# A change to a kernel

A Trainium2 kernel in raw Bass. Each change is traced through the code before it is run; then its result is given, and at the end why.

## The inputs

From the reference program:

~~~python
kernel_name = 'mk_seq_preln_d1_jaxref_r8_d210f3'
~~~

The reference program's inputs, by name, type and shape:

~~~text
L0_attn_hidden_states: float32 [8, 256, 256]
L0_attn_freqs_cis: float32 [256, 32]
L0_attn_Wq: float32 [256, 3072]
L0_attn_Wkv_a: float32 [256, 128]
L0_attn_kv_gamma: float32 [64]
L0_attn_kv_beta: float32 [64]
L0_attn_Wkv_b: float32 [64, 4096]
L0_attn_Wout: float32 [2048, 256]
L0_ffn_gate_w: float32 [256, 8]
L0_ffn_w_gate: float32 [8, 256, 176]
L0_ffn_w_up: float32 [8, 256, 176]
L0_ffn_w_down: float32 [8, 176, 256]
L0_ffn_sw_gate: float32 [256, 352]
L0_ffn_sw_up: float32 [256, 352]
L0_ffn_sw_down: float32 [352, 256]
~~~

## The kernel

This version passes the check below. Parts that the changes do not touch are left out, as marked.

~~~python
from contextlib import ExitStack
import concourse.bass as bass
from concourse import mybir
F32 = mybir.dt.float32
F32R = mybir.dt.float32r
I32 = mybir.dt.int32
ALU = mybir.AluOpType
ACT = mybir.ActivationFunctionType
AX = mybir.AxisListType
P = 128
B, S, D = 8, 256, 256
NT = S // P
# ... lines 13 to 20 left out
HS = 2 * H
ES = -(-HS // P)
# ... lines 23 to 25 left out
TOP = 2
# ... lines 27 to 32 left out
TILES = TOP * B * S // P + E - 1
# ... lines 34 to 36 left out
FIRST = 4
# ... lines 38 to 43 left out
class Events:
    def __init__(self, nc, ctx):
# ... lines 46 to 68 left out
        self.gu_full, self.silu_done, self.unit_done, self.uhi_done, self.ulo_done, self.down_done, self.acc_done = map(
            sem, ("gu_full", "silu_done", "unit_done", "uhi_done", "ulo_done", "down_done", "acc_done"))
# ... lines 71 to 76 left out
        self.gathered = [sem(f"gathered{b}") for b in range(B)]
# ... lines 78 to 84 left out
class Layer:
    def __init__(self, nc, ctx):
# ... lines 87 to 102 left out
        shapes = {"mgu": [P, KD, E, 2, H], "sgu": [P, 2 * KD, HS], "sd": [P, ES, D]}
# ... lines 104 to 109 left out
        self.before = sb("before", [P, P], F32R)
# ... lines 111 to 130 left out
        self.x2 = sb("x2", [P, B, NT, D])
        self.slots = sb("slots", [P, B, TOP, NT], I32)
        self.weight = sb("weight", [P, B, NT, E])
# ... lines 134 to 157 left out
def products(nc):
    def three(out, pairs, start=True, stop=True, skip=False):
        last = None
        terms = [t for sh, sl, mh, ml in pairs for t in ((sh, mh), (sh, ml), (sl, mh))]
        for n, (stat, mov) in enumerate(terms):
# ... lines 163 to 167 left out
    ev, three = L.events, products(nc)
# ... lines 169 to 192 left out
def prepare_act(nc, L, act):
    ev = L.events
    copy = lambda out, src: nc.scalar.activation(out, src, ACT.Copy)
    def prep_normal(b):
# ... lines 197 to 199 left out
        for j in range(NT):
            last = nc.scalar.activation(L.xhat_a[:, j, :], L.x2[:, b, j, :], ACT.Identity, scale=L.rstd_a[:, j:j + 1], bias=L.off_a[:, j:j + 1])
# ... lines 202 to 213 left out
def chains(nc, L, dve):
    vec, bn = nc.vector, L.bn
    def minus_hi(lo, src, hi):
        return vec.tensor_tensor(lo, src, hi.bitcast(F32), ALU.subtract)
    def step(ins, carry=False):
        L.steps += 1
        ins.then_inc(L.events.dve_step, 1)
        dve.wait_ge(L.events.dve_step, L.steps)
        if carry:
            vec.memset(L.carrier[:, :], 0.0)
    def moments(src, mean, var, done):
        for j in range(NT):
            last = vec.bn_stats(bn[:, j, :], src(j))
        step(last, carry=True)
# ... lines 228 to 230 left out
        vec.tensor_scalar(mean[:, :, 0], mean[:, :, 0], -1.0, None, ALU.mult)
        vec.tensor_scalar(var[:, :], mean[:, :, 1], EPS, None, ALU.add).then_inc(done, 1)
    return step, moments, minus_hi
def prepare_dve(nc, L, dve):
    ev, vec = L.events, nc.vector
    step, moments, minus_hi = chains(nc, L, dve)
    kp, krot = L.kp, L.krot
    def prep_moments(b):
# ... lines 239 to 241 left out
        moments(lambda j: L.x2[:, b, j, :], L.mean_a, L.var_a, ev.vara_done)
# ... lines 243 to 250 left out
    def prep_rot(b):
# ... lines 252 to 256 left out
        for n, (x, trig) in enumerate(((evens, L.kcos), (odds, L.ksin), (evens, L.ksin), (odds, L.kcos))):
            last = vec.tensor_tensor(krot[:, n, :, :], x, trig[:, :, :], ALU.mult)
        last.then_inc(ev.kr_done, 1)
    def prep_kn(b):
# ... lines 261 to 264 left out
        for j in range(NT):
            last = vec.tensor_scalar(kp[:, j, 0:RANK], L.kv_spot(b)[:, j * P:j * P + RANK], L.rstd_k[:, j:j + 1], L.off_k[:, j:j + 1],
                                     ALU.mult, ALU.add)
# ... lines 268 to 272 left out
def rounding(nc, L):
    gp, one = nc.gpsimd, L.one
    def hi_of(hi, src):
# ... lines 276 to 278 left out
        return gp.tensor_tensor(hi, src, ones.to_broadcast(list(src.shape)), ALU.mult)
    return hi_of
def prepare_pool(nc, L, pool):
    ev, gp, hi_of = L.events, nc.gpsimd, rounding(nc, L)
    kp, krot = L.kp, L.krot
    def power(var, mean, rstd, off, ready, free, part, done, b):
# ... lines 285 to 289 left out
        gp.tensor_tensor(off[:, :], mean[:, :, 0], rstd[:, :], ALU.mult).then_inc(done, 1)
# ... lines 291 to 294 left out
    def prep_kp(b):
# ... lines 296 to 299 left out
        gp.tensor_tensor(kp[:, :, RANK + HR:P], krot[:, 2, :, :], krot[:, 3, :, :], ALU.add)
# ... lines 301 to 303 left out
        gp.tensor_tensor(lat, lat, wide(L.gamma), ALU.mult).then_inc(ev.kp_part, 1)
        pool.wait_ge(ev.kp_part, b + 1)
        gp.tensor_tensor(lat, lat, wide(L.beta), ALU.add).then_inc(ev.kp_done, 1)
# ... lines 307 to 315 left out
def expert_parts(L, d):
# ... lines 317 to 328 left out
    loads, splits = shared_down(P, 0, ES - 1)
    short = shared_down(HS - (ES - 1) * P, ES - 1, ES)
    parts = [shared(d["sw_gate"], 0), shared(d["sw_up"], 1), (loads + short[0], splits + short[1])]
    for e in (0, HALF):
        parts += [expert(src, g, k, e) for g, src in enumerate((d["w_gate"], d["w_up"])) for k in range(KD)]
# ... lines 334 to 355 left out
def weights(nc, L, d):
    with ExitStack() as ctx:
# ... lines 358 to 385 left out
        with nc.Block() as block:
            @block.sync
            def _(sp):
# ... lines 389 to 391 left out
                def load_x(b):
                    sp.dma_start(L.x2[:, b, :, :], d["x"][b, :, :].rearrange("(j p) m -> p j m", p=P)).then_inc(ev.in_loaded[b], 16)
# ... lines 394 to 409 left out
                for n, (loads, _) in enumerate(L.parts[0:PARTS]):
# ... lines 411 to 449 left out
            def _(pe):
# ... lines 451 to 455 left out
                for n, trig in enumerate((cos4, sin4)):
# ... lines 457 to 494 left out
            def _(dve):
# ... lines 496 to 501 left out
                def step(ins):
                    nonlocal steps
                    steps += 1
                    ins.then_inc(angle_step, 1)
                    dve.wait_ge(angle_step, steps)
# ... lines 507 to 510 left out
                step(nc.vector.tensor_scalar(tu, th, 1.0 / two_pi, to_round, ALU.mult, ALU.add))
                step(nc.vector.tensor_scalar(tu, tu, -to_round, None, ALU.add))
                step(nc.vector.scalar_tensor_tensor(an, tu, -first, th, ALU.mult, ALU.add))
                step(nc.vector.scalar_tensor_tensor(an, tu, -second, an, ALU.mult, ALU.add))
                step(nc.vector.scalar_tensor_tensor(an, tu, -(two_pi - first - second), an, ALU.mult, ALU.add))
                nc.vector.tensor_scalar(an, an, 3.1415925, -3.1415925, ALU.min, ALU.max).then_inc(angle_done, 1)
                dve.wait_ge(angle_done, 1)
                step(nc.vector.scalar_tensor_tensor(tu, an, -1.0, an, ALU.mult, ALU.min))
                nc.vector.tensor_scalar(tu, tu, two_pi / 4, None, ALU.add).then_inc(cos_angle, 1)
                dve.wait_ge(trig_turned, 1)
                even, odd = slice(RANK, RANK + HR), slice(RANK + HR, RANK + DR)
                nc.vector.tensor_scalar(L.qcos[RANK:P, :], L.ps_q[RANK:P, 0, :], SCALE, None, ALU.mult)
                nc.vector.tensor_scalar(L.qsin[even, :], L.ps_m[even, 0, :], -SCALE, None, ALU.mult)
                nc.vector.tensor_scalar(L.qsin[odd, :], L.ps_m[odd, 0, :], SCALE, None, ALU.mult)
# ... lines 525 to 577 left out
            def _(pool):
# ... lines 579 to 588 left out
                for count, stride, base, down in ((E, ROOM, 0, 0), (ROOM // P, P, 0, 0), (TILES, 1, 0, 0), (1, 1, 0, 1), (TILES, P, TOP * TOKENS, 1),
# ... lines 590 to 598 left out
                for g, loaded in enumerate(heads_in):
# ... lines 600 to 611 left out
def loop(nc, L, d):
    ev = L.events
    with ExitStack() as ctx:
# ... lines 615 to 617 left out
        ys = nc.dram_tensor("routed_out", (TOP * TOKENS + TILES * P, D), F32, kind="Internal").ap()
# ... lines 619 to 636 left out
        choice = sb("choice", [P, TOP, NT, E])
        where = sb("where", [P, NT, E])
        row_f = sb("row_f", [P, TOP, NT])
# ... lines 640 to 670 left out
        room = TOP * NT * D
        got = [t[:, :, :, :, :].rearrange("p k e g h -> p (k e g h)").bitcast(F32)[:, n * room:(n + 1) * room].rearrange("p (k j m) -> p k j m", k=TOP, j=NT)
# ... lines 673 to 680 left out
        def gu_spot(n):
            return (L.ps_q, L.ps_s[1])[(n - (n >= ES * FIRST) * ES * FIRST) % 2]
# ... lines 683 to 695 left out
        def _(sp):
# ... lines 697 to 700 left out
            def load_turned(b):
# ... lines 702 to 705 left out
                else:
                    sp.wait_ge(ev.gu_full, ES * (b - 5))
# ... lines 708 to 718 left out
            def store_out(b):
                sp.wait_ge(ev.fin_done, b + 1)
                sp.dma_start(d["out"][b, :, :].rearrange(by_token, p=P), L.x2[:, b, :, :]).then_inc(ev.out_stored, 16)
# ... lines 722 to 725 left out
            def gather(b):
                sp.dma_start(got[b][:, :, :, :].rearrange("p k j m -> p (k j) m"),
                             ys[b * TOP * S:(b + 1) * TOP * S, :].rearrange("(n p) m -> p n m", p=P)).then_inc(ev.gathered[b], 16)
            clear()
            for g in range(PAIRS + NP):
# ... lines 731 to 739 left out
                if g == PAIRS:
                    for b in range(2, FIRST):
# ... lines 742 to 744 left out
            for j in range(TILES):
                load_rows(j)
                if j >= 4 and FIRST <= j < B:
# ... lines 748 to 756 left out
        def _(pe):
# ... lines 758 to 836 left out
            def rank(b):
                pe.wait_ge(ev.masks_done, b + 1)
                for n, (terms, at) in enumerate((([(L.before, 0)], 0), ([(L.ones, 0), (L.before, 1)], 1), ([(L.ones, 0), (L.ones, 1)], 2))):
                    for m, (stat, j) in enumerate(terms):
                        last = nc.tensor.matmul(misc[:, 0, at * E:(at + 1) * E], stat[:, :], both[:, j, :], start=m == 0, stop=m == len(terms) - 1)
                last.then_inc(ev.rank_full, 1)
            def gate_up(b, m):
                n = ES * b + m
# ... lines 845 to 851 left out
                elif n == ES * FIRST:
# ... lines 853 to 862 left out
            def down(b, m):
                n = ES * b + m
# ... lines 865 to 867 left out
                if m == 0 and b >= 1:
                    pe.wait_ge(ev.acc_done, b)
                rows = chunk_rows(m)
                for j in range(NT):
                    last = three(ps_d[:, j, :], [(u_hi[n % 3][0:rows, tile(j)], u_lo[n % 3][0:rows, tile(j)],
                                                       L.sd_hi[0:rows, m, :], L.sd_lo[0:rows, m, :])],
                                 start=m == 0 and j == 0, stop=m == ES - 1, skip=True)
# ... lines 875 to 990 left out
            last = ES * B - 1
            for n in range(ES * FIRST, ES * B + 2):
                if n <= last:
                    if n == ES * FIRST + 1:
                        pe.wait_ge(ev.y_done, TILES)
                    gate_up(*divmod(n, ES))
                if n >= ES * FIRST + 2:
                    down(*divmod(n - 2, ES))
        @block.scalar
        def _(act):
# ... lines 1001 to 1037 left out
            def normal_f(b):
# ... lines 1039 to 1044 left out
                for j in range(NT):
                    last = nc.scalar.activation(xhat_of[b][:, j, 0:D], L.x2[:, b, j, :], ACT.Identity, scale=rstd_f[:, j:j + 1], bias=off_f[:, j:j + 1])
# ... lines 1047 to 1059 left out
            def silu(b, m):
                n = ES * b + m
# ... lines 1062 to 1066 left out
            def unit_hi(b, m):
                n = ES * b + m
# ... lines 1069 to 1164 left out
            for b in range(FIRST, B):
                for m in range(ES):
# ... lines 1167 to 1169 left out
        def _(dve):
# ... lines 1171 to 1174 left out
            def query_cos(g):
# ... lines 1176 to 1178 left out
                vec.tensor_tensor(qf[g % 2][:, :, :], L.ps_q[:, :, :], L.qcos[:, :].unsqueeze(1).to_broadcast([P, 2, S]),
                                  ALU.mult).then_inc(ev.qcos_done, 1)
# ... lines 1181 to 1199 left out
            def attended(g):
# ... lines 1201 to 1204 left out
                vec.tensor_tensor(on[g % 2][:, :], L.ps_o[:, 0, :], norm[:, :], ALU.mult).then_inc(ev.on_done, 1)
            def residual(b):
                dve.wait_ge(ev.out_done, NP * (b + 1))
                vec.tensor_tensor(L.x2[:, b, :, :], L.ps_y[:, :, :], L.x2[:, b, :, :], ALU.add).then_inc(ev.x2_done, 1)
            def moments_f(b):
# ... lines 1210 to 1212 left out
                moments(lambda j: L.x2[:, b, j, :], mean_f, var_f, ev.varf_done)
# ... lines 1214 to 1220 left out
            def masks(b):
                dve.wait_ge(ev.gate_exp_done, b + 1)
                step(vec.reciprocal(einv[:, :], esum[:, :]))
                step(vec.tensor_tensor(score[:, :, 0:E], eprob[:, :, :], einv[:, :].unsqueeze(2).to_broadcast([P, NT, E]), ALU.mult), carry=True)
                for j in range(NT):
                    last = vec.max(L.weight[:, b, j, :], score[:, j, 0:E])
                step(last)
                vec.tensor_copy(first[:, :, 0:1], L.weight[:, b, :, 0:1])
                step(vec.tensor_tensor(L.weight[:, b, :, TOP:E], L.weight[:, b, :, TOP:E],
                                       L.sentinel[:, 0:E - TOP].unsqueeze(1).to_broadcast([P, NT, E - TOP]), ALU.min), carry=True)
                for j in range(NT):
                    vec.match_replace(rest1[:, j, :], first[:, j, :], score[:, j, :], 2.0)
                    last = vec.match_replace(rest2[:, j, :], L.weight[:, b, j, :], score[:, j, :], 2.0)
# ... lines 1234 to 1237 left out
            def places(b):
                dve.wait_ge(ev.rank_full, b + 1)
                got_rank = misc[:, 0, 0:3 * E].rearrange("p (n e) -> p n e", n=3)
                step(vec.tensor_tensor(where[:, :, :], got_rank[:, 0:NT, :], L.base[:, :].unsqueeze(1).to_broadcast([P, NT, E]), ALU.add))
                vec.tensor_tensor(L.base[:, :], got_rank[:, NT, :], L.base[:, :], ALU.add)
                dve.wait_ge(ev.masks_done, b + 1)
                for k in range(TOP):
                    last = vec.tensor_tensor(choice[:, k, :, :], choice[:, k, :, :], where[:, :, :], ALU.mult)
                step(last)
                step(vec.tensor_reduce(row_f[:, :, :], choice[:, :, :, :], AX.X, ALU.add))
                vec.tensor_copy(L.slots[:, b, :, :], row_f[:, :, :]).then_inc(ev.slots_done, 1)
                vec.tensor_copy(xhat_of[b][:, :, D + 1], row_f[:, 0, :]).then_inc(ev.tags_done, 1)
            def tokens(b):
                if b == B - 1:
                    dve.wait_ge(ev.cleared, 16)
                elif b >= 1:
                    dve.wait_ge(ev.scattered, 64 * b)
                vec.tensor_scalar(xhat_of[b][:, :, D], L.token[:, :], float(b * TOP * S), None, ALU.add).then_inc(ev.tags_done, 1)
            def table():
                def by_expert(values):
                    return values.unsqueeze(1).to_broadcast([P, TILES, E])
                step(vec.tensor_tensor(counts[:, :], L.base[:, :], L.first_row[:, :], ALU.subtract))
                vec.tensor_tensor(jump[:, 0:E - 1], counts[:, 1:E], counts[:, 0:E - 1], ALU.subtract)
                vec.tensor_scalar(jump[:, E - 1:E], counts[:, E - 1:E], -1.0, None, ALU.mult)
                step(vec.tensor_tensor(over[:, :, :], counts[:, :].unsqueeze(2).to_broadcast([P, E, ROOM // P]),
                                       L.steps16[:, :].unsqueeze(1).to_broadcast([P, E, ROOM // P]), ALU.is_gt))
                step(vec.tensor_reduce(n_tiles[:, :], over[:, :, :], AX.X, ALU.add))
                step(vec.tensor_tensor_scan(last_tile[:, :], L.ones[:, 0:E].bitcast(F32), n_tiles[:, :], 0.0, ALU.mult, ALU.add))
                step(vec.tensor_tensor(passed[:, :, :], by_expert(last_tile[:, :]),
                                       L.tile_no[:, :].unsqueeze(2).to_broadcast([P, TILES, E]), ALU.is_le))
                step(vec.tensor_tensor(part[:, :, :], passed[:, :, :], by_expert(n_tiles[:, :]), ALU.mult))
                vec.tensor_reduce(begun[:, :], part[:, :, :], AX.X, ALU.add)
                step(vec.tensor_reduce(expert_f[:, :], passed[:, :, :], AX.X, ALU.add))
                vec.tensor_scalar(expert_i[:, :], expert_f[0:1, :], float(E - 1), None, ALU.min).then_inc(ev.table_done, 1)
                vec.tensor_tensor(first_f[:, :], L.tile_no[:, :], begun[:, :], ALU.subtract)
                step(vec.tensor_tensor(passed[:, :, :], passed[:, :, :], by_expert(jump[:, :]), ALU.mult))
                step(vec.tensor_reduce(taken[:, :], passed[:, :, :], AX.X, ALU.add))
                vec.tensor_scalar(first_f[:, :], first_f[:, :], float(P), None, ALU.mult)
                step(vec.tensor_scalar(taken[:, :], taken[:, :], counts[:, 0:1], None, ALU.add))
                step(vec.tensor_scalar(low[:, :], taken[:, :], -float(P), 0.0, ALU.add, ALU.max))
                step(vec.tensor_tensor(low[:, :], low[:, :], first_f[:, :], ALU.min))
                step(vec.scalar_tensor_tensor(row_of[:, :], expert_f[:, :], float(ROOM), low[:, :], ALU.mult, ALU.add))
                vec.tensor_copy(row0_i[:, :], row_of[0:1, :]).then_inc(ev.table_done, 1)
            def leave_out():
                step(vec.tensor_scalar(row_of[:, :], row_of[:, :], L.row_no[:, 0:1], None, ALU.add))
                vec.tensor_tensor(high[:, :], taken[:, :], low[:, :], ALU.subtract)
                step(vec.tensor_tensor(low[:, :], first_f[:, :], low[:, :], ALU.subtract))
                vec.scalar_tensor_tensor(left_out[:, :], high[:, :], L.row_no[:, 0:1], L.spare_row[:, :], ALU.is_le, ALU.mult)
                step(vec.scalar_tensor_tensor(low[:, :], low[:, :], L.row_no[:, 0:1], L.spare_row[:, :], ALU.is_gt, ALU.mult))
                step(vec.tensor_tensor(left_out[:, :], left_out[:, :], low[:, :], ALU.max))
            def rows_to(j):
                dve.wait_ge(ev.xg_loaded[j % 4], 16 * (j // 4 + 1))
                x = xg[j % 4]
                step(vec.scalar_tensor_tensor(is_second[j % 2][:, :], x[:, D + 1:D + 2], row_of[:, j:j + 1], L.second[:, :], ALU.not_equal, ALU.mult))
                vec.scalar_tensor_tensor(to[:, j:j + 1], is_second[j % 2][:, :], x[:, D:D + 1], left_out[:, j:j + 1], ALU.add, ALU.max
                                         ).then_inc(ev.to_done, 1)
            def units(b, m):
                n = ES * b + m
                rows = chunk_rows(m)
                dve.wait_ge(ev.silu_done, n + 1)
                if n >= 2:
                    dve.wait_ge(ev.ulo_done, n - 1)
                vec.tensor_tensor(unit[n % 2][0:rows, :], gu_spot(n)[0:rows, 1, :], gate[n % 2][0:rows, :], ALU.mult).then_inc(ev.unit_done, 1)
            def unit_lo(b, m):
                n = ES * b + m
                rows = chunk_rows(m)
                dve.wait_ge(ev.uhi_done, n + 1)
                if n >= 3:
                    dve.wait_ge(ev.down_done, n - 2)
                minus_hi(u_lo[n % 3][0:rows, :], unit[n % 2][0:rows, :], u_hi[n % 3][0:rows, :]).then_inc(ev.ulo_done, 1)
            def accumulate(b):
                dve.wait_ge(ev.down_done, ES * (b + 1))
                done = ev.acc_done if b < B - 1 else ev.fin_done
                vec.tensor_tensor(L.x2[:, b, :, :], ps_d[:, :, :], L.x2[:, b, :, :], ALU.add).then_inc(done, 1)
            def rows_lo(j):
                dve.wait_ge(ev.xthi_done, j + 1)
                minus_hi(xt_lo[j % 3][:, :, :].rearrange("p k n -> p (k n)"), ps_x[j % 2][:, 0, :],
                         xt_hi[j % 3][:, :, :].rearrange("p k n -> p (k n)")).then_inc(ev.xtlo_done, 1)
            def rows_units(j):
                dve.wait_ge(ev.act_done, j + 1)
                if j >= 2:
                    dve.wait_ge(ev.ut_full, j - 1)
                vec.tensor_tensor(u_g[j % 2][:, :], flat2(ps_g[j % 2])[:, H:2 * H], act_g[j % 2][:, :], ALU.mult).then_inc(ev.u_done, 1)
            def units_lo(j):
# ... lines 1322 to 1339 stand in the diff
            vec.tensor_copy(first[:, :, 1:E], L.sentinel[:, 0:E - 1].unsqueeze(1).to_broadcast([P, NT, E - 1]))
            for n in range(2):
                last = vec.memset(qswap[n][0:RANK, :, :], 0.0)
            last.then_inc(ev.zeros_set, 1)
            for g in range(3):
                query_cos(g)
            maxima(0)
            maxima(1)
            for g in range(PAIRS):
                i, r = divmod(g, NP)
                if pair(g + 3):
                    query_cos(g + 3)
                if pair(g - 2):
                    attended(g - 2)
                inverse(g)
                if pair(g + 1):
                    maxima(2 * (g + 1))
                spread(g)
                if pair(g - 1):
                    probs_lo(2 * (g - 1))
                    probs_lo(2 * (g - 1) + 1)
                if r == 2 and batch(i - 1):
                    residual(i - 1)
                if r == 3 and batch(i + 1):
                    prep_kv(i + 1)
                if r == 4 and batch(i + 1):
                    prep_rot(i + 1)
                if r == 3 and batch(i - 1):
                    moments_f(i - 1)
                if r == 5 and batch(i + 2):
                    prep_moments(i + 2)
                if r == 0 and batch(i - 2):
                    masks(i - 2)
                if g in part_round:
                    split_lo(part_round[g])
                if r == 2 and batch(i + 1):
                    prep_x(i + 1)
                if r == 5 and batch(i + 1):
                    prep_k(i + 1)
                if routed(i, r) == 6 and batch(i - 1):
                    turned_lo(i - 1)
                if routed(i, r) == 7 and batch(i - 1):
                    gate_max(i - 1)
                if r == 5 and batch(i - 1):
                    tokens(i - 1)
                if r == 4 and batch(i + 1):
                    prep_kn(i + 1)
                if r == 1 and batch(i - 2):
                    places(i - 2)
                if pair(g + 1):
                    maxima(2 * (g + 1) + 1)
            attended(PAIRS - 2)
            probs_lo(HEADS - 2)
            probs_lo(HEADS - 1)
            units(0, 0)
            masks(B - 2)
            attended(PAIRS - 1)
            unit_lo(0, 0)
            units(0, 1)
            places(B - 2)
            residual(B - 1)
            moments_f(B - 1)
            unit_lo(0, 1)
            units(0, 2)
            split_lo(PARTS + 3)
            tokens(B - 1)
            unit_lo(0, 2)
            units(1, 0)
            turned_lo(B - 1)
            unit_lo(1, 0)
            accumulate(0)
            gate_max(B - 1)
            units(1, 1)
            unit_lo(1, 1)
            masks(B - 1)
            units(1, 2)
            unit_lo(1, 2)
            units(2, 0)
            places(B - 1)
            table()
            unit_lo(2, 0)
            units(2, 1)
            accumulate(1)
            unit_lo(2, 1)
            units(2, 2)
            unit_lo(2, 2)
            units(3, 0)
            unit_lo(3, 0)
            accumulate(2)
            units(3, 1)
            unit_lo(3, 1)
            leave_out()
            units(3, 2)
            unit_lo(3, 2)
            accumulate(3)
            rows_lo(0)
            rows_to(0)
            rows_lo(1)
            rows_to(1)
            for j in range(TILES + 2):
                if j < TILES:
                    rows_units(j)
                if 0 <= j - 1 < TILES:
                    units_lo(j - 1)
                if j + 2 < TILES:
                    rows_lo(j + 2)
                    rows_to(j + 2)
# ... lines 1447 to 1457 stand in the diff
            hi_of = rounding(nc, L)
            power, power_a, power_k, prep_kp, prep_latents = prepare_pool(nc, L, pool)
            def power_f(b):
                power(var_f, mean_f, rstd_f, off_f, ev.varf_done, ev.xhf_done, ev.rsf_part, ev.rsf_done, b)
            def rotate(g):
                pool.wait_ge(ev.qraw_done, g + 1)
                qs, to = qswap[g % 2][:, :, :], qf[g % 2][:, :, :]
                gp.tensor_tensor(qs, qs, L.qsin[:, :].unsqueeze(1).to_broadcast([P, 2, S]), ALU.mult).then_inc(ev.qrot_part, 1)
                pool.wait_ge(ev.qrot_part, g + 1)
                pool.wait_ge(ev.qcos_done, g + 1)
                gp.tensor_tensor(to, to, qs, ALU.add).then_inc(ev.qrot_done, 1)
            def query_lo(g):
                pool.wait_ge(ev.qhi_done, g + 1)
                gp.tensor_tensor(q_lo[g % 2][:, :, :], qf[g % 2][:, :, :], q_hi[g % 2][:, :, :].bitcast(F32), ALU.subtract).then_inc(ev.qlo_done, 1)
            def attended_lo(g):
                pool.wait_ge(ev.ohi_done, g + 1)
                gp.tensor_tensor(o_lo[g % 2][:, :], on[g % 2][:, :], o_hi[g % 2][:, :].bitcast(F32), ALU.subtract).then_inc(ev.olo_done, 1)
            def scatter(b):
                pool.wait_ge(ev.slots_done, b + 1)
                pool.wait_ge(ev.tags_done, 2 * (b + 1))
                pool.wait_ge(ev.xhf_done, b + 1)
                if b == 0:
                    pool.wait_ge(ev.cleared, 16)
                for k in range(TOP):
                    for j in range(NT):
                        gp.indirect_dma_start(xs[:, :], bass.IndirectOffsetOnAxis(L.slots[:, b, k, j:j + 1], 0), xhat_of[b][:, j, :], None
                                              ).then_inc(ev.scattered, 16)
            def rows_home(j):
                pool.wait_ge(ev.y_done, j + 1)
                pool.wait_ge(ev.to_done, j + 1)
                gp.indirect_dma_start(ys[:, :], bass.IndirectOffsetOnAxis(to[:, j:j + 1], 0), yb[j % 3][:, :], None).then_inc(ev.y_stored[j % 3], 16)
            pool.wait_ge(ev.zeros_set, 3)
            rotate(0)
            rotate(1)
            query_lo(0)
            rotate(2)
            query_lo(1)
            for g in range(PAIRS):
                i, r = divmod(g, NP)
                if r == 4 and batch(i + 1):
                    power_k(i + 1)
                if r == 4 and batch(i - 1):
                    power_f(i - 1)
                if r == 5 and batch(i + 1):
                    prep_kp(i + 1)
                if r == 7 and batch(i + 1):
                    prep_latents(i + 1)
                if r == 7 and batch(i + 2):
                    power_a(i + 2)
                if pair(g - 3):
                    attended_lo(g - 3)
                if r == 2 and batch(i - 2):
                    scatter(i - 2)
                if pair(g + 3):
                    rotate(g + 3)
                if pair(g + 2):
                    query_lo(g + 2)
            attended_lo(PAIRS - 3)
            attended_lo(PAIRS - 2)
            attended_lo(PAIRS - 1)
            power_f(B - 1)
            scatter(B - 2)
            scatter(B - 1)
            for j in range(TILES):
                rows_home(j)
def layer(nc, d):
    with ExitStack() as ctx:
        L = Layer(nc, ctx)
        L.parts = expert_parts(L, d)
        weights(nc, L, d)
        loop(nc, L, d)
_INS = {"L0_attn_hidden_states": "x", "L0_attn_freqs_cis": "freqs", "L0_attn_Wq": "Wq", "L0_attn_Wkv_a": "Wkv_a",
        "L0_attn_kv_gamma": "gamma", "L0_attn_kv_beta": "beta", "L0_attn_Wkv_b": "Wkv_b", "L0_attn_Wout": "Wout",
        "L0_ffn_gate_w": "gate_w", "L0_ffn_w_gate": "w_gate", "L0_ffn_w_up": "w_up", "L0_ffn_w_down": "w_down",
        "L0_ffn_sw_gate": "sw_gate", "L0_ffn_sw_up": "sw_up", "L0_ffn_sw_down": "sw_down"}
def kernel(**inputs):
    import numpy as np
    import concourse.bacc as bacc
    from concourse.bass_utils import run_bass_kernel_spmd
    nc = bacc.Bacc("TRN2", target_bir_lowering=False, num_devices=1)
# ... lines 1538 to 1546 left out
~~~

## The check

Each version is built for the chip and then run in the instruction-level simulator with its race detector on. The run must end, and the outputs must be finite and agree with the reference within bounds. A version can fail by a data race, a semaphore race, a deadlock, NaN or inf, wrong values, a read of memory that it has not written, or a refusal by the build. The simulator fills memory that was never written with NaN and refuses most reads of bytes that still belong to an earlier tile.

## Change 1, to the kernel above

~~~diff
--- before.py
+++ after.py
@@ -1322,18 +1322,18 @@
                 dve.wait_ge(ev.uthi_done, j + 1)
                 minus_hi(ut_lo[j % 2][0:HK, :, :].rearrange("p c n -> p (c n)"), ps_u[j % 2][0:HK, 0, :],
                          ut_hi[j % 2][0:HK, :, :].rearrange("p c n -> p (c n)")).then_inc(ev.utlo_done, 1)
-            finished = {ES * FIRST + 3 + n: n for n in range(B)}
-            def finish(b):
-                if b < B - 1:
-                    dve.wait_ge(ev.acc_done, b + 1)
-                dve.wait_ge(ev.gathered[b], 16)
-                for k in range(TOP):
-                    for j in range(NT):
-                        last = vec.scalar_tensor_tensor(L.x2[:, b, j, :], got[b][:, k, j, :], L.weight[:, b, j, k:k + 1], L.x2[:, b, j, :],
-                                                        ALU.mult, ALU.add)
-                    if k == 0 or b == B - 1:
-                        step(last)
-                if b < B - 1:
+            finished = {ES * FIRST + 3 + n: b for n, b in enumerate((*range(B - 2), B - 1, B - 2))}
+            def finish(b, k):
+                if k == 0:
+                    if b < B - 1:
+                        dve.wait_ge(ev.acc_done, b + 1)
+                    dve.wait_ge(ev.gathered[b], 16)
+                for j in range(NT):
+                    last = vec.scalar_tensor_tensor(L.x2[:, b, j, :], got[b][:, k, j, :], L.weight[:, b, j, k:k + 1], L.x2[:, b, j, :],
+                                                    ALU.mult, ALU.add)
+                if k == 0 or b == B - 1:
+                    step(last)
+                else:
                     last.then_inc(ev.fin_done, 1)
             vec.memset(flat2(xhat_g), 0.0)
             vec.tensor_copy(score[:, :, E:2 * E], L.sentinel[:, :].unsqueeze(1).to_broadcast([P, NT, E]))
@@ -1447,11 +1447,14 @@
             for n in range(ES * FIRST, ES * B + 1):
                 if n < ES * B:
                     units(*divmod(n, ES))
+                if n in finished:
+                    finish(finished[n], 0)
+                if n < ES * B:
                     unit_lo(*divmod(n, ES))
+                if n in finished:
+                    finish(finished[n], 1)
                 if n % ES == 0 and n > ES * FIRST:
                     accumulate(n // ES - 1)
-                if n in finished:
-                    finish(finished[n])
         @block.gpsimd
         def _(pool):
             gp = nc.gpsimd
~~~

### Trace

1. Hunks in order.
 - `finished`: keys stay `ES * FIRST + 3 + n`, but the batch order becomes 0..B-3, B-1, B-2.
 - `finish(b)` becomes `finish(b, k)`. Its waits on `acc_done` and `gathered[b]` move under `k == 0`, `step(last)` runs for `k == 0 or b == B - 1`, and the `fin_done` increment sits in the else branch. It touches `L.x2`, `got[b]`, `L.weight`, `dve_step` and `fin_done`.
 - Tail loop: `finish(.,0)` goes between `units(n)` and `unit_lo(n)`, and `finish(.,1)` between `unit_lo(n)` and `accumulate`. The old call after `accumulate` is gone.

2. Numbers. The straight-line calls `units(0,0..2)` followed by `units(1,0)` show ES = 3. FIRST = 4, B = 8, NT = 2, TOP = 2. The loop runs n = 12..24. The tuple is (0,1,2,3,4,5,7,6), so `finished` = {15:0, 16:1, 17:2, 18:3, 19:4, 20:5, 21:7, 22:6}. All eight batches appear once. Every key lies in 12..24, and all are below 24, so `units` and `unit_lo` surround each pair of calls.

3. Is each `acc_done` wait satisfiable at its new place? `accumulate` runs on `n % 3 == 0 and n > 12`: n=15 gives batch 4, 18 gives 5, 21 gives 6, 24 gives 7. Batches 0..3 are accumulated before the loop.
 - n=15: `finish(0,0)` waits `acc_done >= 1`, and four increments were issued earlier.
 - n=19: `finish(4,0)` waits for 5; `accumulate(4)` was issued at n=15.
 - n=20: `finish(5,0)` waits for 6; `accumulate(5)` was issued at n=18.
 - n=21: `finish(7,0)` skips this wait.
 - n=22: `finish(6,0)` waits for 7; `accumulate(6)` was issued at n=21, now after `finish(7,1)`.
 Without the swap, `finish(6,0)` at n=21 would stand ahead of its own `accumulate(6)`; the new tuple removes exactly that cycle.

4. Can `accumulate` itself be starved by an earlier finish? `accumulate(4)` at n=15 waits `down_done >= 15`. PE issues down(14) at its n=16, after `gate_up(16)`. The spot for 16 was last used by chunk 14, whose `units` ran already. Chunk 14's `unit_lo` also precedes. The finish ahead of it adds the wait on `gathered[0]`.

5. Does a gather depend on something Vector now withholds? `finish(.,0)` at n now precedes `unit_lo(n)` and `accumulate`. For n=15, `units(15)` needs `silu_done >= 16`, hence gate_up(15). PE runs `pe.wait_ge(ev.y_done, TILES)` at n=13, before gate_up(13). So when `units(15)` has passed, all routed outputs exist. Pool's `rows_home(j)` waits only `y_done` and `to_done`, besides queue order; every `rows_to(j)` was issued before this loop. The scatters thus progress without `unit_lo(15)`.
 The `got` views lie over a 5-D tensor with dims k e g h, the shape of `mgu`; those expert weights have had their last matmul once all y tiles are done. `gather(b)` as printed contains no wait, but the SP lines that call it are left out.

6. Does the 7-before-6 order need gather(7) before something finish(6) releases? Each batch has its own `gathered[b]`, so a count cannot be met by another batch's DMA. `finish(7,0)` needs 16 on `gathered[7]`. A cycle would require SP to put `store_out(6)`, which waits `fin_done >= 7`, before `gather(7)`. No printed line does that; the callers are unseen, so this remains the residual doubt. If SP put `store_out(5)` first, it would still proceed, since the sixth `fin_done` increment is issued at n=20.

7. `fin_done` order. `store_out(b)` waits `fin_done >= b + 1`, so increments must arrive in batch order. Finishes 0..5 give 1..6 at n=15..20. `finish(7,0)` and `finish(7,1)` both take `step(last)` and add nothing. `finish(6,1)` gives 7 at n=22. `accumulate(7)` gives 8 at n=24 through `done = ... ev.fin_done`. Value 7 therefore still means x2[6] is final and value 8 means x2[7] is final. For k=1, b<7 the else branch is reached once per batch, on the j=1 instruction. The j=0 instruction precedes it in Vector's strict FIFO queue, as the Trainium skill describes in its PSUM page.

8. Same-engine read after write. `finish(b,1)` reads `L.x2[:, b, j, :]` that `finish(b,0)` wrote. The skill's Vector engine page warns that the pipeline drain does not make this safe without a semaphore. Here k==0 always ends in `step(last)`: increment `dve_step`, then `dve.wait_ge(ev.dve_step, L.steps)`, before `unit_lo` and k=1 are issued. At n=24, `accumulate(7)` reads x2[7] after `finish(7,1)`, which also stepped because b == B - 1. At n=22, `finish(6,0)` reads x2[6] behind the wait for `acc_done >= 7`. All three pairs have a wait.

9. Is x2[7] ready one trip earlier? Its last writer is `residual(B - 1)`, before `moments_f(B - 1)`, whose chain steps. ScalarE's read in `normal_f(7)` feeds `xhf_done`, which `scatter(7)` waits on. The routed rows of that batch pass through it, and a complete gather follows these. So `gathered[7]` stands behind that read to the extent that SP's gathers follow the stores. `L.weight[:, 7, :, :]` comes from `masks(B - 1)`, whose results feed the later `places` and `table` steps, long before n=21.

10. The neighbours around the insertion. `units(n)` writes `unit[n % 2]`; `unit_lo(n)` reads it behind `uhi_done >= n + 1`, which needs `unit_done`. The finish touches neither `unit`, `u_lo` nor PSUM. Delaying `unit_lo(n)` delays `ulo_done`, so PE's down(n) and the later reuse of `unit[n % 2]` at `units(n+2)` come later but are still gated. ps_d is read only by `accumulate`, and PE's `pe.wait_ge(ev.acc_done, b)` keeps the next batch out. No bank sees a new pair of engines.

11. Step counter. `step` counts in `L.steps` while code is emitted and waits at once, so moving calls keeps increments and targets in the same order. The count is still one per finish for b<7 and two for b=7.

12. Values and operands. Each x2 element gets shared sum, k=0, k=1 in the same order (batch 7: k=0, k=1, shared), as previously emitted. The `scalar_tensor_tensor` operands are unchanged SBUF views.

13. Weighing. The riskiest new arrangement is `finish(7,0)` ahead of `accumulate(6)` and `finish(6,*)`. It is closed on Vector by the skipped `acc_done` wait for b=7 and by `fin_done` coming only from `finish(6,1)` and then `accumulate(7)`. The read of x2 across the split is closed by `step(last)`. Only the unprinted order of SP's gathers could still produce a deadlock. The forecast is a pass.

Verdict before the run: it passes the check (chance of passing: 88 in 100).

### Result

The version passed the check. It also gave the right result on a Trainium2 chip.

## Why change 1 passed

A near version deadlocked:

~~~text
DeadlockException: Deadlock detected!
simulate(): machine quiescent with 5 timeline(s) still parked — deadlock:
  Core 0: DVE waits for an instruction of its own.
  Core 0: DVE is stuck at I-14337 (EventSemaphore, just before kernel.py:1332): acc_done (Sem177) is 6 and must be >= 7. DVE I-14347 (TensorTensor, kernel.py:1311) would add 1, but comes 7 instructions after this wait, on the same engine.
[cut]
~~~

From that version to this one:

~~~diff
--- before.py
+++ after.py
@@ -1323,5 +1323,5 @@
                 minus_hi(ut_lo[j % 2][0:HK, :, :].rearrange("p c n -> p (c n)"), ps_u[j % 2][0:HK, 0, :],
                          ut_hi[j % 2][0:HK, :, :].rearrange("p c n -> p (c n)")).then_inc(ev.utlo_done, 1)
-            finished = {ES * FIRST + 3 + n: n for n in range(B)}
+            finished = {ES * FIRST + 3 + n: b for n, b in enumerate((*range(B - 2), B - 1, B - 2))}
             def finish(b, k):
                 if k == 0:
~~~

The change issues both halves of `finish` before `accumulate(n // ES - 1)` in the same trip; the old loop issued the single call after it. `finish(b, 0)` with `b < B - 1` waits `acc_done >= b + 1`, and that increment comes from `accumulate(b)` on the same in-order Vector queue. So `accumulate(b)` must be issued before the loop or in an earlier trip. It runs at n = 15, 18, 21, 24 for b = 4, 5, 6, 7.

With the order 0..7, batch 6 falls on n = 21: `finish(6, 0)` waits for 7 while `accumulate(6)` stands later in that trip. The near version's message says just this: `acc_done` is 6 and must be >= 7, and the TensorTensor that would add 1 comes 7 instructions later on the same engine. That version differs only in the `finished` line.

The tuple `(*range(B - 2), B - 1, B - 2)` puts batch 7 at n = 21, where `if b < B - 1` skips the wait, and batch 6 at n = 22, after `accumulate(6)`. Batches 4 and 5 have margin: n = 19 after 15, and n = 20 after 18. `fin_done` stays in batch order, because batch 7 increments it only in `accumulate(7)` at n = 24. The deciding rule comes from the code and the message.

The trace in hindsight. Step 3 decided it: it recounted the trips and named the cycle that the swap removes, the one the near version ran into. Step 7 correctly kept the meaning of `fin_done`.

Step 2 is false in "`units` and `unit_lo` surround each pair of calls": `unit_lo(n)` stands between the two, and `finish(.,1)` follows it, as steps 1 and 8 have it. Nothing later depended on the wrong wording.

Step 6 left open whether SP puts `store_out(6)` ahead of `gather(7)`; the completed run shows that no such cycle arises. Steps 4, 5, 9 and 10 rest partly on left-out lines: waits in `gate_up`, the tensors under `got`, the order of gathers, and other uses of `ps_d`.

To carry over. When a consumer is moved ahead of a producer call on the same in-order engine, tabulate for each trip the semaphore value it waits for and the trip in which that increment is issued. Check the trip where both fall together, and whether reordering the batches keeps the meaning of shared counters such as `fin_done`.
